# A change to a kernel

A Trainium2 kernel in raw Bass. Each change is traced through the code before it is run; then its result is given, and at the end why.

## The inputs

From the reference program:

~~~python
kernel_name = 'mk_adaln_attn_ffn_d1_seqx_r4_2db937'
~~~

The reference program's inputs, by name, type and shape:

~~~text
x: float32 [32, 64, 1024]
cond_128: float32 [32, 128]
fside_S_0: float32 [64]
L0_cond_W0: float32 [128, 128]
L0_cond_b0: float32 [128]
L0_cond_W1: float32 [128, 128]
L0_cond_b1: float32 [128]
L0_cond_W2: float32 [128, 8]
L0_cond_b2: float32 [8]
L0_cond_weight: float32 [8, 64, 64, 1]
L0_cond_bias_k: float32 [8, 64]
L0_attn_w_attn: float32 [3072, 1024]
L0_attn_w_proj: float32 [1024, 1024]
L0_attn_adapter_wte: float32 [10, 1024]
L0_attn_gating: float32 [1]
L0_cond2_weight: float32 [64, 16, 9]
L0_cond2_c_weight: float32 [64, 128]
L0_ffn_W_base: float32 [1024, 1024]
L0_ffn_b_base: float32 [1024]
L0_ffn_W_router: float32 [8, 1024]
L0_ffn_A: float32 [8, 16, 1024]
L0_ffn_B: float32 [8, 1024, 16]
~~~

## The kernel

This version passes the check below. Parts that the changes do not touch are left out, as marked.

~~~python
from contextlib import ExitStack
import numpy as np
import concourse.bass as bass
from concourse import mybir
F32 = mybir.dt.float32
F32R = mybir.dt.float32r
U32 = mybir.dt.uint32
ALU = mybir.AluOpType
ACT = mybir.ActivationFunctionType
AX = mybir.AxisListType.X
ds = bass.ds
P = 128
NB, NC, L = 32, 64, 1024
TOK = NB * NC
HD = 32
GH = P // HD
NG = L // P
UT = 512
NU = TOK // UT
UB = UT // NC
UP = UB // 2
KC = L // P
NP = NB // 2
NA = 10
NE, RANK = 8, 16
NM = 8
OB = NC * NM // P
TAPS, CG = 9, 16
KW = 2 * NC + 2 * NA
PH = 8
CONV = NC // CG
NF = L + NE * RANK + NE
# ... lines 33 to 36 left out
Q_, K_, V_ = 0, 1, 2
# ... lines 38 to 40 left out
def wait(eng, sem, value):
    if not isinstance(value, int) or value > 0:
        eng.wait_ge(sem, value)
def split_passes(hi_l, lo_l, hi_r, lo_r):
    return ((hi_l, hi_r), (hi_l, lo_r), (lo_l, hi_r))
class Space:
    def __init__(self, nc, prefix, at):
        self.nc, self.prefix, self.at = nc, prefix, at
    def take(self, name, shape, dt=F32):
        t = self.nc.alloc_sbuf_tensor_at(f"{self.prefix}_{name}", shape, dt, offset=self.at)
        self.at += -(-int(np.prod(shape[1:])) * 4 // 32) * 32
        return t
# ... lines 53 to 55 left out
def mixing(nc, ctx, d, psum, z, z_f, ctx_dram, first_weights, at):
# ... lines 57 to 60 left out
    sb = Space(nc, "m", at).take
    def sem(name):
        return ctx.enter_context(nc.semaphore(name))
# ... lines 64 to 88 left out
    ctx_out = sem("m_ctx_out")
# ... lines 90 to 107 left out
    NCONST = 4
# ... lines 109 to 116 left out
    def sync(sp):
# ... lines 118 to 128 left out
        sp.dma_start(ctx_dram.rearrange("a (b o) -> (a b) o", o=NC), ctx_bias[:]).then_inc(ctx_out, 16)
# ... lines 130 to 134 left out
    def tensor(pe):
# ... lines 136 to 149 left out
        for n in range(OB):
            for b in range(2):
                mm = pe.matmul(agg_psum[n // 2][NC * b:NC * (b + 1), 256 * (n % 2):256 * (n % 2 + 1)],
                               mixw[:, n * NC:(n + 1) * NC], att_sel[:, b, :, :].rearrange("p o i -> p (o i)"),
                               start=True, stop=True)
            if n % 2:
                mm.then_inc(agg_mm, 1)
# ... lines 157 to 162 left out
        def turn(it):
            for j in range(NX):
# ... lines 165 to 169 left out
                for c in range(KC):
                    mm = pe.matmul(zbank[j][c // 4][:, (c % 4) * P:(c % 4 + 1) * P],
# ... lines 172 to 174 left out
                mm.then_inc(z_mm[j], 1)
# ... lines 176 to 185 left out
    def scalar(act):
# ... lines 187 to 193 left out
        for b in range(2):
            agg_copy(lambda o, i: act.activation(o, i, ACT.Copy), 0, b).then_inc(agg_copied, 1)
        for n in range(1, OB, 2):
            act.wait_ge(aggb_mm, n + 1)
            bias_copy(lambda o, i: act.activation(o, i, ACT.Copy), n).then_inc(aggb_copied[1], 1)
        def split_weights():
            act.wait_ge(w_in, 16)
            for x in (K_, Q_, V_):
                act.activation(whi[:, :, x, :], wst[:, :, x, :], ACT.Copy).then_inc(w_hi[x], 1)
        def turn(it):
            for j in range(NX):
                act.wait_ge(z_sum[j], it + 1)
                act.activation(z_place(z, it, j, 0, 0, KC), zt[j][:], ACT.Copy).then_inc(z_hi[j], 1)
# ... lines 207 to 217 left out
    def vector(dve):
# ... lines 219 to 227 left out
        dve.tensor_scalar(att[:], bank[0][0:NB, 128:128 + NM], stat[:, 0:1], None, ALU.subtract).then_inc(soft, 1)
# ... lines 229 to 233 left out
        dve.tensor_scalar(att_wide[:], att[:].rearrange("b (a k) -> b a k", a=1).broadcast_to([NB, P // NM, NM]),
                          stat[:, 2:3], None, ALU.mult).then_inc(soft, 1)
        dve.wait_ge(att_turned, 1)
        dve.tensor_tensor(
            att_sel[:],
            bank[1][:, 0:NB].rearrange("p (i b a) -> p b a i", b=2, a=1).broadcast_to([P, 2, P // NM, NP]),
            pick.rearrange("p (b o a) -> p b o a", b=1, a=1).broadcast_to([P, 2, P // NM, NP]), ALU.mult
# ... lines 241 to 250 left out
        def split_weights(names):
            for x in names:
                dve.wait_ge(w_hi[x], 1)
                dve.tensor_tensor(wlo[:, :, x, :], wst[:, :, x, :], whi_f[:, :, x, :], ALU.subtract
# ... lines 255 to 258 left out
        def turn(it):
            for j in range(NX):
# ... lines 261 to 263 left out
                for half in range(2):
                    z = dve.tensor_tensor(
                        zt[j][:, 4 * half:4 * half + 4, :],
                        zbank[j][half][:].rearrange("p (c t) -> p c t", t=P),
                        aggb[:, ds((it * NX + j) * P, P)].rearrange("p (a t) -> p a t", a=1).broadcast_to([P, 4, P]),
# ... lines 269 to 274 left out
        turns(dve, turn, lambda: split_weights((K_,)))
        make_lo(NP // NX - 1, NX - 1)
        split_weights((Q_, V_))
    return (sync, gpsimd, tensor, scalar, vector), ctx_out, z_sum, z_lo_dve, z_lo_pool
def program(nc, d, psum, z, zbase, y_dram, x1_dram, ctx_dram, weights, out):
    wst, whi, wlo, whi_f, w_in, w_hi, w_lo = weights
    bank = [psum[:, 512 * i:512 * (i + 1)] for i in range(8)]
    with ExitStack() as ctx:
        def sem(name):
# ... lines 284 to 305 stand in the diff
        wte2_parts = wte2[:, 0:KC * 2 * NA].rearrange("p (c b a) -> p c b a", b=2, a=NA)
# ... lines 307 to 313 stand in the diff
        attn = Space(nc, "a", both.at)
        sb = attn.take
# ... lines 316 to 326 left out
        vbd = sb("vbd", [P, UP, 2, 2, 2 * HD])
# ... lines 328 to 333 left out
        aT = sb("aT", [P, UT], F32R)
        akv = sb("akv", [2 * NA, 2 * P])
        avbd = sb("avbd", [P, P], F32R)
        avs = sb("avs", [P, P])
        avh = sb("avh", [P, P], F32R)
        asel = sb("asel", [2 * NA, P])
        afold = sb("afold", [2 * NA, NA])
# ... lines 341 to 353 stand in the diff
        lg = sb("lg", [P, NE])
        top = sb("top", [P, 8])
# ... lines 356 to 370 stand in the diff
        score_slots = psum[:, 0:2 * UP * SW].rearrange("p (j c) -> p j c", c=SW)
        AKT, AVS = 2 * P, 3 * P
        AR = GH * NA
        bF, bC, bP, bT = psum[:, 0:3 * 512], psum[:, 3 * 512:5 * 512], psum[:, 5 * 512:7 * 512], psum[:, 7 * 512:8 * 512]
        CW = 388
        cuts = [(512 * i, CW * i, min(CW * (i + 1), NF)) for i in range(3)]
        HID = 512 * 2 + L - 2 * CW
# ... lines 378 to 381 left out
        mm_done = {Q_: sem("a_q_mm"), K_: sem("a_k_mm"), V_: sem("a_v_mm")}
        turned = {Q_: sem("a_q_turned"), K_: sem("a_k_turned")}
        rotated = {Q_: sem("a_q_rotated"), K_: sem("a_k_rotated")}
# ... lines 385 to 389 left out
        scores = sem("a_scores")
# ... lines 391 to 400 left out
        ashifted = sem("a_ashifted")
# ... lines 402 to 405 left out
        aprobs = sem("a_aprobs")
# ... lines 407 to 418 left out
        y_copied = sem("a_y_copied")
        y_out = sem("a_y_out")
        NCONST, NCLEAR, NFCONST = 10, 4, 3
        fconsts = sem("f_consts")
# ... lines 423 to 435 stand in the diff
        x_in = sem("f_x_in")
        proj_mm = sem("f_proj_mm")
# ... lines 438 to 444 stand in the diff
        c_hi = sem("f_c_hi")
        c_lo = sem("f_c_lo")
# ... lines 447 to 461 left out
        parts, ctx_out, z_sum, z_lo_dve, z_lo_pool = mixing(
            nc, ctx, d, psum, z, z[:, :, :, :, :].bitcast(F32), ctx_dram, weights, adapters_at)
# ... lines 464 to 469 left out
            return isinstance(g, int) and g == 0 and u == 0
        def last(g):
# ... lines 472 to 480 stand in the diff
            wait_z(sp, NU)
# ... lines 482 to 497 stand in the diff
            def load_x(p):
                wait(sp, x1_set, p)
                sp.dma_start(xt[:], d["x"][ds(p * 2, 2)].rearrange("b c l -> (b c) l")).then_inc(x_in, 16)
            def early(u):
                if u == 1:
                    sp.wait_ge(mm_done[V_], NU * (NG - 1) + 1)
# ... lines 504 to 515 stand in the diff
                if not first(g, u):
                    store_y(*((g, u - 1) if u else (g - 1, NU - 1)))
                if u == 2 and not last(g):
                    for x in (Q_, K_, V_):
                        sp.wait_ge(w_lo[x], g + 1)
                    sp.dma_start(wst[:], d["wqkvT"][ds(g + 1, 1)].rearrange("a p k x c -> p (a k) x c")
                                 ).then_inc(w_in, 16)
            def put_aside(p):
                sp.wait_ge(x1_set, p + 1)
                sp.dma_start(x1_dram[ds(p, 1)].rearrange("a t l -> (a t) l"), x1[:]).then_inc(x1_out, 16)
            def spread(p):
                sp.wait_ge(x1_out, 16 * (p + 1))
                wait(sp, conv_mm, 2 * p)
                for f in range(PH):
                    q, u = (f - TAPS // 2) % PH, int(f < TAPS // 2)
                    sp.dma_start(x8[CG * f:CG * (f + 1), :, u:u + L // PH],
                                 x1_dram[ds(p, 1)].rearrange("a (g c) (q m) -> (a c) g q m", c=CG, q=PH)[:, :, q, :]
                                 ).then_inc(x8_in, 16)
            def store_out(p):
                sp.wait_ge(out_set, p + 1)
# ... lines 536 to 558 stand in the diff
                if ahead >= 2:
                    load_x(p + 2)
# ... lines 561 to 571 stand in the diff
            mix_gpsimd(pool)
            wait_z(pool, NU)
            for t in (kbd, vbd):
# ... lines 575 to 591 stand in the diff
                pool.tensor_tensor(x1b[:].rearrange("p (m q) -> p q m", q=PH), x1[:].rearrange("p (q m) -> p q m", q=PH),
                                   bbase[:].rearrange("p (m q) -> p q m", q=PH), ALU.add).then_inc(x1b_set, 1)
# ... lines 594 to 601 stand in the diff
        @block.tensor
        def _(pe):
            mix_tensor(pe)
            def attend_scores(m, groups):
                pe.wait_ge(rotated[Q_], m + 1)
# ... lines 607 to 609 left out
                wait(pe, ashifted, m)
                pe.wait_ge(akbd_set, groups)
                pe.wait_ge(avs_set, groups)
                for s in range(UP):
                    for b in range(2):
                        for t in range(2):
                            heads = slice(2 * HD * t, 2 * HD * (t + 1))
                            at = (s % 2) * SW
                            mm = pe.matmul(bS[2 * t + s // 2][NC * b:NC * b + NC, at:at + KW],
                                           qr[heads, (2 * s + b) * NC:(2 * s + b + 1) * NC],
                                           kbd[heads, 2 * s + b, :], start=True, stop=True)
                            if s == UP - 1 and b == 1:
                                mm.then_inc(scores, 1)
            def attend_transposes(m):
                pe.wait_ge(aprobs, 2 * m + 2)
# ... lines 625 to 629 left out
                for t, dst in enumerate(bPT):
                    pe.wait_ge(probs, 2 * m + t + 1)
                    for j in range(4):
                        tr = pe.transpose(dst[:, j * P:(j + 1) * P],
# ... lines 634 to 649 stand in the diff
            def turn_adapter(g):
                pe.wait_ge(akv_copied, g + 1)
                pe.matmul(bAD[:, AVS:AVS + P], asel[:], akv[:, P:2 * P], start=True, stop=True)
                pe.matmul(bAD[:, AKT:AKT + NA], akv[:, 0:P], afold[:], start=True, stop=True).then_inc(ak_tr, 1)
            def project_qkv(x, dst, g, u):
                pe.wait_ge(w_lo[x], g + 1)
                for c in range(KC):
                    if x == V_ and u == 0 and c == KC // 2:
                        turn_adapter(g)
                    for i, (w, zs) in enumerate(split_passes(whi, wlo, z[:, u, 0, c, :], z[:, u, 1, c, :])):
                        mm = pe.matmul(dst, w[:, c, x, :], zs,
                                       start=(c == 0 and i == 0), stop=(c == KC - 1 and i == 2))
                mm.then_inc(mm_done[x], 1)
            def turn_values(m):
                pe.wait_ge(vT_copied, m + 1)
                for i in range(UP):
                    tr = pe.transpose(bV[:, i * P:(i + 1) * P], vT[:, i * P:(i + 1) * P], ident[:])
                tr.then_inc(v_tr, 1)
            def project_adapter(g, n):
                pe.wait_ge(wte_lo, 1)
                pe.wait_ge(w_lo[V_], g + 1)
                wait(pe, ashifted, n)
                for c in range(KC):
                    for i, w in enumerate((whi, wlo)):
                        mm = pe.matmul(bAD[:, 0:2 * P], wte2[:, c * 2 * NA:c * 2 * NA + P],
                                       w[:, c, K_:V_ + 1, :].rearrange("p x c -> p (x c)"),
                                       start=(c == 0 and i == 0), stop=(c == KC - 1 and i == 1))
                mm.then_inc(akv_mm, 1)
            def unit_step(g, u):
# ... lines 679 to 683 left out
                if not att:
                    for j in range(2):
                        pe.wait_ge(z_sum[j], NP // UP)
# ... lines 687 to 689 left out
                wait(pe, turned[K_], n)
                project_qkv(K_, bK, g, u)
                wait(pe, turned[Q_], n)
                project_qkv(Q_, bQ, g, u)
# ... lines 694 to 698 left out
                project_qkv(V_, bV, g, u)
                if att:
                    attend_values(n - 1, groups)
            def project_out(p, c0, c1):
                if c0 == 0:
# ... lines 704 to 710 stand in the diff
                if c1 == KC:
                    mm.then_inc(proj_mm, 1)
            def convolve(p):
                pe.wait_ge(x8_in, 16 * PH * (p + 1))
                wait(pe, conv_set, 2 * p)
                for b in range(2):
                    for g in range(CONV):
                        for j in range(2):
                            o = 512 * b + P * g
                            mm = pe.matmul(bC[:, o:o + P], x8[:, CONV * b + g, j:j + P], toep[:, g, j, :],
                                           start=(j == 0), stop=(j == 1))
# ... lines 722 to 728 stand in the diff
                    for k in columns:
# ... lines 730 to 736 stand in the diff
                        if c == KC - 1 and i == 2 and k == 1:
                            mm.then_inc(ffn_mm, 1)
# ... lines 739 to 742 left out
            def low_rank(p):
# ... lines 744 to 746 left out
                for k in (2, 0, 1):
                    at, n0, n1 = cuts[k]
                    n1 = min(n1, L)
                    for h, w in split_passes(hwThi, hwTlo, loraBhi, loraBlo):
                        mm = pe.matmul(bF[:, at:at + n1 - n0], h[:], w[:, n0:n1],
                                       start=False, stop=True, skip_group_check=True)
                    if k != 0:
                        mm.then_inc(lora_mm, 1)
# ... lines 755 to 786 stand in the diff
                        turn_hidden(p)
                    for c in range(KC):
                        last_layer(p, (k,), c)
                if ahead == 1:
                    convolve(p + 1)
                low_rank(p)
            for p in range(NP):
                pair_step(p, min(3, NP - 1 - p))
        @block.scalar
        def _(act):
# ... lines 797 to 799 left out
            act.activation(wte2_parts[:, :, 0, :], wte[:], ACT.Copy).then_inc(wte_hi, 1)
            def split_hi(x, g, n):
                act.wait_ge(w_in, 16 * g + 16)
                wait(act, mm_done[x], n)
                if x != Q_:
                    wait(act, akv_mm, g)
                act.activation(whi[:, :, x, :], wst[:, :, x, :], ACT.Copy).then_inc(w_hi[x], 1)
            def attend_exp(m):
# ... lines 808 to 810 left out
                act.wait_ge(ashifted, m + 1)
                act.activation(atmp[:], atmp[:], ACT.Exp, scale=ASCALE).then_inc(aexped, 1)
            def attend_copies(m):
                act.wait_ge(a_tr, m + 1)
                wait(act, y_mm, m)
                act.activation(aT[:], bAT[:], ACT.Copy).then_inc(aT_copied, 1)
                for t, src in enumerate(bPT):
                    act.wait_ge(p_tr, 2 * m + t + 1)
                    act.activation(pT[t][:].rearrange("p s q -> p (s q)"), src[:], ACT.Copy).then_inc(pT_copied, 1)
# ... lines 820 to 826 stand in the diff
                    act.wait_ge(wp_in, 16 * KC)
                    act.activation(wphi[:, c, :], wp_raw[:, c, :], ACT.Copy).then_inc(wp_hi, 1)
# ... lines 829 to 840 stand in the diff
                    act.wait_ge(conv_set, 2 * p + b + 1)
                    act.activation(chi[:, :, NC * b:NC * (b + 1)], ct[:, :, NC * b:NC * (b + 1)], ACT.Copy
                                   ).then_inc(c_hi, 1)
            def route_and_copy(p):
# ... lines 845 to 848 left out
                act.activation(hwThi[:], bT[:, 0:P], ACT.Copy).then_inc(hwT_hi, 1)
            def unit_step(g, u):
                n = NU * g + u
# ... lines 852 to 857 stand in the diff
                    cp = act.activation(kbd[HD * h:HD * (h + 1), :, h % 2 * NC:(h % 2 + 1) * NC],
                                        kr[HD * h:HD * (h + 1), :].rearrange("p (b k) -> p b k", k=NC), ACT.Copy)
                cp.then_inc(kbd_set, 1)
                if refill(g, u):
                    split_hi(K_, g + 1, n + 1)
                if u == 0:
                    act.wait_ge(akv_mm, g + 1)
                    wait(act, ak_tr, g)
# ... lines 866 to 875 stand in the diff
                    act.wait_ge(ak_tr, g + 1)
                    wait(act, scores, 2 * n)
                    for h in range(GH):
                        at = 2 * NC + h % 2 * NA
                        cp = act.activation(kbd[HD * h:HD * (h + 1), :, at:at + NA],
                                            bAD[HD * h:HD * (h + 1), AKT:AKT + NA].rearrange("p (b a) -> p b a", b=1)
                                            .broadcast_to([HD, UB, NA]), ACT.Copy)
                    cp.then_inc(akbd_set, 1)
                act.wait_ge(mm_done[V_], n + 1)
                wait(act, v_tr, n)
                act.activation(vT[:], bV[:], ACT.Copy).then_inc(vT_copied, 1)
                if refill(g, u):
                    split_hi(V_, g + 1, n + 1)
# ... lines 889 to 892 left out
                for b in range(2):
                    for h in range(2):
                        cp = act.activation(
                            vbd[NC * h:NC * (h + 1), :, b, :, HD * h:HD * (h + 1)],
# ... lines 897 to 921 stand in the diff
                    split_conv(p + 1)
            for p in range(NP):
                pair_step(p, min(3, NP - 1 - p))
        @block.vector
        def _(dve):
# ... lines 927 to 929 left out
            dve.memset(x8[P // 2:P, :, L // PH:L // PH + 1], 0.0).then_inc(edges, 1)
            dve.wait_ge(wte_hi, 1)
            dve.tensor_tensor(wte2_parts[:, :, 1, :], wte[:], wte2_parts[:, :, 0, :].bitcast(F32), ALU.subtract
                              ).then_inc(wte_lo, 1)
            def split_lo(x, g, n):
                dve.wait_ge(w_hi[x], g + 1)
                wait(dve, mm_done[x], n)
                if x != Q_:
                    wait(dve, akv_mm, g)
                dve.tensor_tensor(wlo[:, :, x, :], wst[:, :, x, :], whi_f[:, :, x, :], ALU.subtract
                                  ).then_inc(w_lo[x], 1)
            def rotate(x, src, dst, n, used, count):
                tab = [t[:].rearrange("p (a k) -> p a k", a=1).broadcast_to([P, UB, NC]) for t in (cosT, sinT)]
                i = 0 if x == K_ else 2
                dve.wait_ge(mm_done[x], n + 1)
                wait(dve, rotated[Q_ if x == K_ else K_], n if x == K_ else n + 1)
                for s, c in used:
                    wait(dve, s, c)
                dve.tensor_tensor(dst[:].rearrange("p (b k) -> p b k", k=NC),
                                  src[:].rearrange("p (b k) -> p b k", k=NC), tab[0], ALU.mult).then_inc(rot_step, 1)
                dve.stream_shuffle(rot[:], src[:], HALF_SWAP).then_inc(turned[x], 1)
                dve.wait_ge(turned[x], n + 1)
# ... lines 952 to 954 left out
                dve.tensor_tensor(dst[:], dst[:], rot[:], ALU.add).then_inc(rotated[x], 1)
            def attend_softmax(m):
                maskb = mask[:].rearrange("p (a b k) -> p a b k", a=1, b=1).broadcast_to([P, UP, 2, NC])
                def spread(t, k):
                    return stat[:, t, k, :].rearrange("p (a b) -> p a b", b=1).broadcast_to([P, 8, NC])
                def aspread(k):
                    return astat[:, k, :].rearrange("p (a b) -> p a b", b=1).broadcast_to([P, UP * GH, NA])
                for t in range(2):
                    dve.wait_ge(scores, 2 * m + t + 1)
# ... lines 964 to 970 left out
                    dve.tensor_tensor(prob[t][:], prob[t][:], spread(t, 0), ALU.subtract).then_inc(shifted, 1)
# ... lines 972 to 974 left out
                wait(dve, aprobs, 2 * m)
                dve.tensor_tensor(atmp[:].rearrange("p (j h) a -> p j h a", h=2), asrc,
                                  aspread(0).rearrange("p (j h) a -> p j h a", h=2), ALU.subtract).then_inc(ashifted, 1)
                for t in range(2):
# ... lines 979 to 983 left out
                    dve.tensor_tensor(prob[t][:], prob[t][:], spread(t, 2), ALU.mult).then_inc(probs, 1)
# ... lines 985 to 997 left out
                dve.wait_ge(aprob_hi, m + 1)
                dve.tensor_tensor(parts[:, 1], flat, parts[:, 0].bitcast(F32), ALU.subtract).then_inc(aprobs, 1)
# ... lines 1000 to 1017 stand in the diff
                wait(dve, x1b_set, p)
                wait(dve, x1_out, 16 * p)
                dve.tensor_tensor(x1[:].rearrange("p (q m) -> p m q", q=PH), bP.rearrange("p (m q) -> p m q", q=PH),
                                  xt[:].rearrange("p (m q) -> p m q", q=PH), ALU.add).then_inc(x1_set, 1)
# ... lines 1022 to 1034 stand in the diff
                                      ).then_inc(c_lo, 1)
            def router(p):
                base = ROUTE_ALL * p
                count = [0]
                def then(ins):
                    ins.then_inc(route, 1)
                    count[0] += 1
                    dve.wait_ge(route, base + count[0])
                dve.wait_ge(hidden_mm, p + 1)
                dve.tensor_copy(lg[:], bF[:, HID + P:HID + P + NE]).then_inc(route, 1)
                count[0] += 1
                then(dve.max(top[:], bF[:, HID + P:HID + P + NE]))
                dve.tensor_tensor(rs[:, 0:1], top[:, 1:2], top[:, 0:1], ALU.subtract).then_inc(route, 1)
                count[0] += 1
                assert count[0] == ROUTE_EXP
# ... lines 1050 to 1056 left out
                for k in range(2):
                    then(dve.tensor_scalar(we[:, k, :], iota[:], rs[:, 4 + k:5 + k], rs[:, 6 + k:7 + k],
                                           ALU.is_equal, ALU.mult))
                then(dve.tensor_tensor(we[:, 2, :], we[:, 0, :], we[:, 1, :], ALU.add))
                assert count[0] == ROUTE_ALL
                wait(dve, hw_tr, p)
                dve.tensor_tensor(hw[:].rearrange("p (e r) -> p e r", r=RANK),
                                  bF[:, HID:HID + P].rearrange("p (e r) -> p e r", r=RANK),
                                  we[:, 2, :].rearrange("p (e a) -> p e a", a=1).broadcast_to([P, NE, RANK]),
# ... lines 1066 to 1068 left out
                dve.tensor_tensor(hwTlo[:], bT[:, 0:P], hwThi[:].bitcast(F32), ALU.subtract).then_inc(hwT_set, 1)
            def finish(p):
# ... lines 1071 to 1073 left out
                dve.tensor_tensor(osb[:, 2 * CW:L], bF[:, 1024:HID], x1b[:, 2 * CW:L], ALU.add).then_inc(hidden_free, 1)
                dve.wait_ge(lora_mm, 2 * p + 2)
                dve.tensor_tensor(osb[:, 0:2 * CW].rearrange("p (a c) -> p a c", a=2),
                                  bF[:, 0:1024].rearrange("p (a c) -> p a c", a=2)[:, :, 0:CW],
                                  x1b[:, 0:2 * CW].rearrange("p (a c) -> p a c", a=2), ALU.add).then_inc(out_set, 1)
            def unit_step(g, u):
                n = NU * g + u
# ... lines 1081 to 1088 stand in the diff
                    split_lo(Q_, g + 1, n + 1)
                    split_lo(V_, g + 1, n + 1)
                if u == 0:
                    dve.wait_ge(akbd_set, g + 1)
                    wait(dve, avbd_set, g)
                    dve.tensor_tensor(avs[:], bAD[:, AVS:AVS + P], amask[:], ALU.mult).then_inc(avs_set, 1)
                    dve.wait_ge(avs_set, g + 1)
                    dve.tensor_scalar(avh[:], avs[:], alow[:, 0:1], None, ALU.mult).then_inc(avh_set, 1)
# ... lines 1097 to 1123 stand in the diff
                    finish(p)
                if ahead >= 1:
                    convolved(p + 1)
                if ahead < 2:
                    finish(p)
                if ahead >= 2:
                    residual(p + 2)
            for p in range(NP):
                pair_step(p, min(3, NP - 1 - p))
ROUTE_EXP, ROUTE_ALL = 3, 12
def build(nc, d, out):
    y_dram = nc.dram_tensor("y_scratch", (NP, P, NG, P), F32).ap()
    ctx_dram = nc.dram_tensor("ctx_scratch", (1, TOK), F32).ap()
    x1_dram = nc.dram_tensor("x1_scratch", (NP, P, L), F32).ap()
    with ExitStack() as ctx:
        psum = ctx.enter_context(nc.psum_tensor("psum", [P, 8 * 512], F32))
        zbase = -(-nc.sbuf_base // 32) * 32
# ... lines 1141 to 1145 left out
        w_his = {x: ctx.enter_context(nc.semaphore(f"w_hi_set{x}")) for x in (Q_, K_, V_)}
        w_los = {x: ctx.enter_context(nc.semaphore(f"w_lo_set{x}")) for x in (Q_, K_, V_)}
        weights = (wst, whi, wlo, whi[:, :, :, :].bitcast(F32), w_in, w_his, w_los)
        program(nc, d, psum, z, zbase, y_dram, x1_dram, ctx_dram, weights, out)
def constants():
    theta = (1.0 / 10000.0 ** (np.arange(0, HD, 2, dtype=np.float32) / HD)).astype(np.float32)
# ... lines 1152 to 1155 left out
    row, part = np.arange(P) % (GH * NA), np.arange(P) // (GH * NA)
    return {
        "asel": ((row[None, :] % NA == np.arange(2 * NA)[:, None] % NA) & (part < 3)[None, :]).astype(np.float32),
        "afold": np.tile(np.eye(NA, dtype=np.float32), (2, 1)),
        "alow": (part == 2)[:, None].astype(np.float32),
        "amask": ((row[:, None] // NA == np.arange(P)[None, :] // HD) & (part < 3)[:, None]).astype(np.float32),
# ... lines 1162 to 1165 left out
        "iota": np.tile(np.arange(NE, dtype=np.float32), (P, 1)),
    }
def layouts(v):
    w = v["L0_cond2_weight"]
    toep = np.zeros((P, CONV, 2, P), np.float32)
    for g in range(CONV):
# ... lines 1172 to 1177 left out
    last = np.concatenate([v["L0_ffn_W_base"], v["L0_ffn_A"].reshape(NE * RANK, L), v["L0_ffn_W_router"]], 0)
# ... lines 1179 to 1210 left out
~~~

## The check

Each version is built for the chip and then run in the instruction-level simulator with its race detector on. The run must end, and the outputs must be finite and agree with the reference within bounds. A version can fail by a data race, a semaphore race, a deadlock, NaN or inf, wrong values, a read of memory that it has not written, or a refusal by the build. The simulator fills memory that was never written with NaN and refuses most reads of bytes that still belong to an earlier tile.

## Change 1, to the kernel above

~~~diff
--- before.py
+++ after.py
@@ -284,22 +284,29 @@
             return ctx.enter_context(nc.semaphore(name))
         Z = 2 * KC * UT * 4
         front = Space(nc, "f", zbase)
+        def alias(name, t, shape):
+            return Space(nc, "f", t.manual_sbuf_range[0]).take(name, shape, F32R)
         wp_raw = front.take("wp_raw", [P, KC, L])
+        wplo = alias("wplo", wp_raw, [P, KC, L])
         wphi = front.take("wphi", [P, KC, L], F32R)
-        wplo = front.take("wplo", [P, KC, L], F32R)
-        wfhi = front.take("wfhi", [P, KC, NF], F32R)
-        wflo = front.take("wflo", [P, KC, NF], F32R)
-        over = Space(nc, "f", zbase)
+        over = Space(nc, "f", front.at)
+        front.at += Z
+        wfhi = [front.take(f"wfhi{i}", [P, NF], F32R) for i in range(KC - 1)]
+        front.at = zbase + NU * Z
+        wf_raw = [front.take(f"wf_raw{i}", [P, NF]) for i in range(KC)]
+        wflo = [alias(f"wflo{i}", raw, [P, NF]) for i, raw in enumerate(wf_raw)]
+        wfhi.append(front.take(f"wfhi{KC - 1}", [P, NF], F32R))
         yst = over.take("yst", [P, KC, P])
         yhi = over.take("yhi", [P, KC, P], F32R)
         ylo = over.take("ylo", [P, KC, P], F32R)
         xt = over.take("xt", [P, L])
         x1 = over.take("x1", [P, L])
-        raw0 = Space(nc, "f", over.at).take("wf_raw0", [P, NF])
         x1b = over.take("x1b", [P, L])
         osb = over.take("osb", [P, L])
         ct = over.take("ct", [P, KC, P])
-        assert over.at == zbase + Z
+        assert over.at == zbase + 3 * Z
+        y_hi_lo = [(yhi, ylo)] * NP
+        y_hi_lo[1] = tuple(alias(f"y{part}_next", w[KC - 1], [P, KC, P]) for part, w in (("hi", wfhi), ("lo", wf_raw)))
         adapters_at = zbase + NU * Z + 3 * KC * 3 * P * 4
         adapters = Space(nc, "a", adapters_at)
         wte2 = adapters.take("wte2", [P, KC * 2 * NA + P - 2 * NA], F32R)
@@ -307,7 +314,7 @@
         adapters.at = max(adapters.at, front.at)
         both = Space(nc, "", adapters.at)
         ident = both.take("ident", [P, P])
-        loraB = both.take("loraB", [P, L])
+        bbase = both.take("bbase", [P, L])
         toep = both.take("toep", [P, CONV, 2, P])
         iota = both.take("iota", [P, NE])
         x8 = both.take("x8", [P, 2 * CONV, L // PH + 1])
@@ -341,13 +348,13 @@
         alow = sb("alow", [P, 1])
         amask = sb("amask", [P, P])
         ysb = sb("ysb", [P, UT])
+        NCTX = 2
+        ctxb = [sb(f"ctxb{i}", [P, P]) for i in range(NCTX)]
         pairs = Space(nc, "f", both.at)
         sb = pairs.take
-        raw2 = Space(nc, "f", both.at).take("wf_raw2", [P, NF])
         chi = sb("chi", [P, KC, P], F32R)
         clo = sb("clo", [P, KC, P], F32R)
         assert pairs.at == both.at + UB * GH * NC * 4
-        raw1 = sb("wf_raw1", [P, NF])
         hw = sb("hw", [P, P])
         hwThi = sb("hwThi", [P, P], F32R)
         hwTlo = sb("hwTlo", [P, P], F32R)
@@ -356,15 +363,10 @@
         topi = sb("topi", [P, 8], U32)
         rs = sb("rs", [P, 8])
         we = sb("we", [P, 3, NE])
-        ctxb = sb("ctxb", [P, TOK])
-        bbase = sb("bbase", [P, L])
+        loraB = sb("loraB", [P, L])
         loraBhi = sb("loraBhi", [P, L], F32R)
         loraBlo = sb("loraBlo", [P, L], F32R)
         assert attn.at <= nc.sbuf_usable_end and pairs.at <= nc.sbuf_usable_end
-        NST = 3
-        wf_raw = [raw0[:], raw1[:], raw2[:]]
-        PL = 5
-        WF_DVE = (2, 5, 7)
         bS, bY, bQ, bK, bV = bank[0:4], bank[4], bank[5], bank[6], bank[7]
         bAT, bPT, bAD = bS[0], bS[1:3], bS[3]
         SW = 2 * P
@@ -423,13 +425,11 @@
         edges = sem("f_edges")
         wp_in = sem("f_wp_in")
         wp_hi = sem("f_wp_hi")
-        wp_lo_pool = sem("f_wp_lo_pool")
-        wp_lo_dve = sem("f_wp_lo_dve")
-        wf_in = [sem(f"f_wf_in{i}") for i in range(NST)]
+        wp_lo = sem("f_wp_lo")
+        wf_in = [sem(f"f_wf_in{i}") for i in range(KC)]
         wf_hi_set = sem("f_wf_hi")
-        wf_lo_pool = sem("f_wf_lo_pool")
-        wf_lo_dve = sem("f_wf_lo_dve")
-        ctxb_in = sem("f_ctxb_in")
+        wf_lo = sem("f_wf_lo")
+        ctxb_in = [sem(f"f_ctxb_in{i}") for i in range(NCTX)]
         y_in = sem("f_y_in")
         y_hi = sem("f_y_hi")
         y_lo = sem("f_y_lo")
@@ -438,7 +438,7 @@
         x1_set = sem("f_x1_set")
         x1b_set = sem("f_x1b_set")
         x1_out = sem("f_x1_out")
-        bbase_in = sem("f_bbase_in")
+        loraB_in = sem("f_loraB_in")
         x8_in = sem("f_x8_in")
         conv_mm = sem("f_conv_mm")
         conv_set = sem("f_conv_set")
@@ -472,9 +472,10 @@
             return isinstance(g, int) and g == NG - 1
         def refill(g, u):
             return u == NU - 1 and not last(g)
-        def wf_lo_count(i):
-            made = [k for k in range(i + 1) if (k in WF_DVE) == (i in WF_DVE)]
-            return (wf_lo_dve if i in WF_DVE else wf_lo_pool), len(made)
+        def y_free(p):
+            return {1: 0, 2: 1}.get(p, p)
+        def y_bank(m):
+            return bY if m < NG * NU - 1 else bV
         @block.sync
         def _(sp):
             mix_sync(sp)
@@ -482,16 +483,18 @@
             for dst, src in ((wte, "wteT"), (cosT, "cos"), (sinT, "sin"), (mask, "mask"), (ident, "ident"),
                              (gate, "gate"), (asel, "asel"), (amask, "amask"), (afold, "afold"), (alow, "alow")):
                 sp.dma_start(dst[:], d[src]).then_inc(consts, 16)
-            for dst, src in ((iota, "iota"), (loraB, "loraB"), (toep, "toep")):
+            for dst, src in ((iota, "iota"), (bbase, "bbase"), (toep, "toep")):
                 sp.dma_start(dst[:], d[src]).then_inc(fconsts, 16)
             def store_y(g, u):
                 sp.wait_ge(y_copied, NU * g + u + 1)
                 sp.dma_start(y_dram[u * UP:(u + 1) * UP, :, ds(g, 1), :].rearrange("i p a t -> p i (a t)"),
                              ysb[:].rearrange("p (i t) -> p i t", i=UP)).then_inc(y_out, 16)
             def load_wf(i):
-                if i >= NST:
-                    sp.wait_ge(*wf_lo_count(i - NST))
-                sp.dma_start(wf_raw[i % NST], d["wffnT"][i]).then_inc(wf_in[i % NST], 16)
+                sp.dma_start(wf_raw[i][:], d["wffnT"][i]).then_inc(wf_in[i], 16)
+            def load_ctx(p):
+                if p >= NCTX:
+                    sp.wait_ge(conv_set, 2 * (p - NCTX + 1))
+                sp.dma_start(ctxb[p % NCTX][:], ctx_dram[:, ds(p * P, P)].broadcast_to([P, P])).then_inc(ctxb_in[p % NCTX], 16)
             def load_y(p):
                 wait(sp, y_lo, p)
                 sp.dma_start(yst[:], y_dram[ds(p, 1)].rearrange("a p k t -> p (a k) t")).then_inc(y_in, 16)
@@ -504,12 +507,16 @@
                     for c in range(KC):
                         sp.dma_start(wp_raw[:, c, :], d["wprojT"][c]).then_inc(wp_in, 16)
                 if u == NU - 1:
-                    sp.wait_ge(wp_lo_pool, PL)
+                    sp.wait_ge(mm_done[V_], NU * NG - 1)
                     sp.wait_ge(y_out, 16 * (NU * (NG - 1) + 1))
                     load_y(0)
                     load_x(0)
-                    sp.wait_ge(wp_lo_dve, KC - PL)
                     load_wf(0)
+                    load_wf(1)
+                    sp.wait_ge(ctx_out, 16)
+                    for p in range(NCTX):
+                        load_ctx(p)
+                    load_y(1)
             def unit_step(g, u):
                 if last(g):
                     early(u)
@@ -536,23 +543,17 @@
                 sp.dma_start(out[ds(p * 2, 2)].rearrange("b c l -> (b c) l"), osb[:]).then_inc(stored, 16)
             for n in range(NG * NU):
                 unit_step(n // NU, n % NU)
-            sp.wait_ge(scores, 2 * NG * NU)
-            for i in range(1, NST + 1):
+            for i in range(2, KC - 1):
+                sp.wait_ge(mm_done[V_], NU * NG)
                 load_wf(i)
-            load_y(1)
-            for i in range(NST + 1, 2 * NST):
-                load_wf(i)
+            load_y(2)
             put_aside(0)
-            load_wf(2 * NST)
+            load_x(1)
+            spread(0)
+            sp.wait_ge(proj_mm, 2)
+            load_wf(KC - 1)
             store_y(NG - 1, NU - 1)
-            sp.wait_ge(ctx_out, 16)
-            sp.dma_start(ctxb[:], ctx_dram.broadcast_to([P, TOK])).then_inc(ctxb_in, 16)
-            spread(0)
-            load_wf(KC - 1)
-            load_x(1)
-            sp.wait_ge(y_out, 16 * NG * NU)
-            sp.dma_start(bbase[:], d["bbase"]).then_inc(bbase_in, 16)
-            load_y(2)
+            sp.dma_start(loraB[:], d["loraB"]).then_inc(loraB_in, 16)
             put_aside(1)
             spread(1)
             def pair_step(p, ahead):
@@ -561,11 +562,14 @@
                 if ahead >= 3:
                     load_y(p + 3)
                 store_out(p)
+                if p + NCTX < NP:
+                    load_ctx(p + NCTX)
                 if ahead >= 2:
                     put_aside(p + 2)
                     spread(p + 2)
             for p in range(NP):
                 pair_step(p, min(3, NP - 1 - p))
+            sp.wait_ge(y_out, 16 * NG * NU)
             sp.wait_ge(stored, 16 * NP)
         @block.gpsimd
         def _(pool):
@@ -575,17 +579,6 @@
                 pool.memset(t[:], 0.0).then_inc(cleared, 1)
             for t in (wte2, aprob):
                 pool.memset(t[:].bitcast(F32), 0.0).then_inc(cleared, 1)
-            pool.wait_ge(mm_done[V_], NU * NG - 1)
-            for c in range(PL):
-                pool.wait_ge(wp_hi, c + 1)
-                pool.tensor_tensor(wplo[:, c, :], wp_raw[:, c, :], wphi[:, c, :].bitcast(F32), ALU.subtract
-                                   ).then_inc(wp_lo_pool, 1)
-            for i in range(KC):
-                if i not in WF_DVE:
-                    pool.wait_ge(wf_hi_set, i + 1)
-                    pool.tensor_tensor(wflo[:, i, :], wf_raw[i % NST], wfhi[:, i, :].bitcast(F32), ALU.subtract
-                                       ).then_inc(wf_lo_pool, 1)
-            pool.wait_ge(fconsts, 16 * NFCONST)
             def add_bias(p):
                 pool.wait_ge(x1_set, p + 1)
                 wait(pool, out_set, p)
@@ -594,8 +587,7 @@
             def pair_step(p, ahead):
                 if ahead >= 1:
                     add_bias(p + 1)
-            pool.wait_ge(wf_lo_pool, KC - len(WF_DVE))
-            pool.wait_ge(bbase_in, 16)
+            pool.wait_ge(aprobs, 2 * NG * NU)
             add_bias(0)
             for p in range(NP):
                 pair_step(p, min(3, NP - 1 - p))
@@ -634,16 +626,17 @@
                                           prob[t][:, 2 * j:2 * j + 2, :].rearrange("p h k -> p (h k)"), ident[:])
                     tr.then_inc(p_tr, 1)
             def attend_values(m, groups):
+                y = y_bank(m)
                 pe.wait_ge(aT_copied, m + 1)
                 pe.wait_ge(avbd_set, groups)
                 wait(pe, y_copied, m)
-                pe.matmul(bY[:], avbd[:], aT[:], start=True, stop=True)
+                pe.matmul(y[:], avbd[:], aT[:], start=True, stop=True)
                 pe.wait_ge(vbd_set, m + 1)
                 pe.wait_ge(pT_copied, 2 * m + 2)
                 for s in range(UP):
                     for b in range(2):
                         for hp in range(2):
-                            mm = pe.matmul(bY[2 * HD * hp:2 * HD * (hp + 1), (2 * s + b) * NC:(2 * s + b + 1) * NC],
+                            mm = pe.matmul(y[2 * HD * hp:2 * HD * (hp + 1), (2 * s + b) * NC:(2 * s + b + 1) * NC],
                                            vbd[:, s, b, hp, :], pT[hp][:, s, NC * b:NC * b + NC],
                                            start=False, stop=True, skip_group_check=True)
                 mm.then_inc(y_mm, 1)
@@ -704,7 +697,9 @@
                     pe.wait_ge(y_lo, p + 1)
                     wait(pe, x1_set, p)
                 for c in range(c0, c1):
-                    for i, (y, w) in enumerate(split_passes(yhi, ylo, wphi, wplo)):
+                    if p == 0:
+                        pe.wait_ge(wp_lo, c + 1)
+                    for i, (y, w) in enumerate(split_passes(*y_hi_lo[p], wphi, wplo)):
                         for n in range(2):
                             mm = pe.matmul(bP[:, n * 512:(n + 1) * 512], y[:, c, :], w[:, c, n * 512:(n + 1) * 512],
                                            start=(c == 0 and i == 0), stop=(c == KC - 1 and i == 2))
@@ -722,7 +717,7 @@
                     mm.then_inc(conv_mm, 1)
             def last_layer(p, columns, c):
                 if isinstance(p, int) and p == 0:
-                    pe.wait_ge(*wf_lo_count(c))
+                    pe.wait_ge(wf_lo, c + 1)
                 if c == 0:
                     pe.wait_ge(c_lo, 2 * (p + 1))
                 for i, (a, w) in enumerate(split_passes(chi, clo, wfhi, wflo)):
@@ -730,7 +725,7 @@
                         if c == 0 and i == 0:
                             wait(pe, bank_free[k], p)
                         at, n0, n1 = cuts[k]
-                        mm = pe.matmul(bF[:, at:at + n1 - n0], a[:, c, :], w[:, c, n0:n1],
+                        mm = pe.matmul(bF[:, at:at + n1 - n0], a[:, c, :], w[c][:, n0:n1],
                                        start=(c == 0 and i == 0), stop=(c == KC - 1 and i == 2))
                         if c == KC - 1 and i == 2 and k == 2:
                             mm.then_inc(hidden_mm, 1)
@@ -755,32 +750,32 @@
             for n in range(NG * NU):
                 unit_step(n // NU, n % NU)
             m = NG * NU - 1
+            pe.wait_ge(turned[Q_], NG * NU)
+            pe.wait_ge(turned[K_], NG * NU)
+            project_out(0, 0, KC)
             attend_scores(m, NG)
             turn_values(m)
-            pe.wait_ge(turned[Q_], NG * NU)
-            pe.wait_ge(turned[K_], NG * NU)
-            pe.wait_ge(wp_lo_pool, PL)
-            pe.wait_ge(wp_lo_dve, KC - PL)
-            project_out(0, 0, KC)
+            project_out(1, 0, 6)
             attend_transposes(m)
+            project_out(1, 6, KC)
             attend_values(m, NG)
-            project_out(1, 0, 6)
             pe.wait_ge(fconsts, 16 * NFCONST)
-            pe.wait_ge(y_copied, NG * NU)
-            pe.wait_ge(ashifted, NG * NU)
             pe.wait_ge(edges, 2)
             convolve(0)
-            project_out(1, 6, KC)
+            project_out(2, 0, 2)
             def pair_step(p, ahead):
                 if ahead >= 2:
                     for c in range(KC):
                         last_layer(p, (2, 0, 1), c)
-                    project_out(p + 2, 0, 3)
+                    c0, c1, c2 = (2, 5, 7) if p == 0 else (0, 3, 5)
+                    project_out(p + 2, c0, c1)
+                    if p == 0:
+                        pe.wait_ge(y_copied, NG * NU)
                     turn_hidden(p)
-                    project_out(p + 2, 3, 5)
+                    project_out(p + 2, c1, c2)
                     low_rank(p)
                     convolve(p + 1)
-                    project_out(p + 2, 5, KC)
+                    project_out(p + 2, c2, KC)
                     return
                 for k in (2, 0, 1):
                     if k == 1:
@@ -820,7 +815,7 @@
             def y_copy(m):
                 act.wait_ge(y_mm, m + 1)
                 wait(act, y_out, 16 * m)
-                act.activation(ysb[:], bY[:], ACT.Copy).then_inc(y_copied, 1)
+                act.activation(ysb[:], y_bank(m)[:], ACT.Copy).then_inc(y_copied, 1)
             def wproj_hi(c0, c1):
                 for c in range(c0, c1):
                     act.wait_ge(mm_done[V_], NU * (NG - 1) + 2)
@@ -829,12 +824,14 @@
             def wffn_hi(i0, i1):
                 for i in range(i0, i1):
                     act.wait_ge(mm_done[V_], NU * NG)
-                    act.wait_ge(wf_in[i % NST], 16 * (i // NST + 1))
-                    act.activation(wfhi[:, i, :], wf_raw[i % NST], ACT.Copy).then_inc(wf_hi_set, 1)
+                    act.wait_ge(wf_in[i], 16)
+                    act.activation(wfhi[i][:], wf_raw[i][:], ACT.Copy).then_inc(wf_hi_set, 1)
             def split_y(p):
                 act.wait_ge(y_in, 16 * (p + 1))
-                wait(act, proj_mm, p)
-                act.activation(yhi[:], yst[:], ACT.Copy).then_inc(y_hi, 1)
+                wait(act, proj_mm, y_free(p))
+                if p == 1:
+                    act.wait_ge(mm_done[V_], NU * NG)
+                act.activation(y_hi_lo[p][0][:], yst[:], ACT.Copy).then_inc(y_hi, 1)
             def split_conv(p):
                 wait(act, ffn_mm, p)
                 for b in range(2):
@@ -852,6 +849,11 @@
                 att = not first(g, u)
                 if att:
                     attend_exp(n - 1)
+                if last(g) and u == 2:
+                    wproj_hi(0, 6)
+                if last(g) and u == NU - 1:
+                    split_y(0)
+                    wproj_hi(6, KC)
                 act.wait_ge(rotated[K_], n + 1)
                 wait(act, scores, 2 * n)
                 for h in range(GH):
@@ -866,10 +868,6 @@
                     act.activation(akv[:], bAD[0:2 * NA, 0:2 * P], ACT.Copy).then_inc(akv_copied, 1)
                 if att:
                     attend_copies(n - 1)
-                if last(g) and u == 2:
-                    wproj_hi(0, 4)
-                if last(g) and u == NU - 1:
-                    split_y(0)
                 if refill(g, u):
                     split_hi(Q_, g + 1, n + 1)
                 if u == 0:
@@ -897,25 +895,22 @@
                             bV[NC * b:NC * (b + 1), :].rearrange("p (s a h e) -> p s a h e", s=UP, a=2, h=2)[:, :, :, h, :],
                             ACT.Copy)
                 cp.then_inc(vbd_set, 1)
-                if last(g) and u == 2:
-                    wproj_hi(4, KC)
             for n in range(NG * NU):
                 unit_step(n // NU, n % NU)
-            wffn_hi(0, 1)
             m = NG * NU - 1
+            split_y(1)
+            wffn_hi(0, 4)
             attend_exp(m)
-            wffn_hi(1, 4)
+            split_y(2)
+            wffn_hi(4, KC - 1)
             attend_copies(m)
-            split_y(1)
             y_copy(m)
-            wffn_hi(4, KC - 1)
-            act.wait_ge(y_out, 16 * NG * NU)
-            act.wait_ge(fconsts, 16 * NFCONST)
+            split_conv(0)
+            wffn_hi(KC - 1, KC)
+            act.wait_ge(loraB_in, 16)
             act.activation(loraBhi[:], loraB[:], ACT.Copy).then_inc(lora_hi, 1)
-            wffn_hi(KC - 1, KC)
-            split_conv(0)
             def pair_step(p, ahead):
-                if ahead >= 2:
+                if ahead >= 2 and p > 0:
                     split_y(p + 2)
                 route_and_copy(p)
                 if ahead >= 1:
@@ -1000,18 +995,18 @@
                 dve.tensor_copy(parts[:, 2], parts[:, 0].bitcast(F32)).then_inc(aprobs, 1)
             def wproj_lo(c0, c1):
                 for c in range(c0, c1):
-                    dve.wait_ge(mm_done[V_], NU * NG - 1)
                     dve.wait_ge(wp_hi, c + 1)
                     dve.tensor_tensor(wplo[:, c, :], wp_raw[:, c, :], wphi[:, c, :].bitcast(F32), ALU.subtract
-                                      ).then_inc(wp_lo_dve, 1)
+                                      ).then_inc(wp_lo, 1)
             def wffn_lo(i):
                 dve.wait_ge(wf_hi_set, i + 1)
-                dve.tensor_tensor(wflo[:, i, :], wf_raw[i % NST], wfhi[:, i, :].bitcast(F32), ALU.subtract
-                                  ).then_inc(wf_lo_dve, 1)
+                dve.tensor_tensor(wflo[i][:], wf_raw[i][:], wfhi[i][:].bitcast(F32), ALU.subtract).then_inc(wf_lo, 1)
             def split_y(p):
                 dve.wait_ge(y_hi, p + 1)
-                wait(dve, proj_mm, p)
-                dve.tensor_tensor(ylo[:], yst[:], yhi[:].bitcast(F32), ALU.subtract).then_inc(y_lo, 1)
+                wait(dve, proj_mm, y_free(p))
+                if p == 1:
+                    dve.wait_ge(mm_done[V_], NU * NG)
+                dve.tensor_tensor(y_hi_lo[p][1][:], yst[:], y_hi_lo[p][0][:].bitcast(F32), ALU.subtract).then_inc(y_lo, 1)
             def residual(p):
                 dve.wait_ge(proj_mm, p + 1)
                 dve.wait_ge(x_in, 16 * (p + 1))
@@ -1022,13 +1017,14 @@
             def convolved(p):
                 wait(dve, c_lo, 2 * p)
                 wait(dve, ffn_mm, p)
+                dve.wait_ge(ctxb_in[p % NCTX], 16 * (p // NCTX + 1))
                 for b in range(2):
                     tokens = slice(NC * b, NC * (b + 1))
                     dve.wait_ge(conv_mm, 2 * p + b + 1)
                     dve.tensor_tensor(
                         ct[:, :, tokens].rearrange("p q (g o) -> p g q o", g=CONV),
                         bC[:, 512 * b:512 * (b + 1)].rearrange("p (g q o) -> p g q o", g=CONV, q=PH),
-                        ctxb[:, ds(p * P + b * NC, NC)].rearrange("p (g a o) -> p g a o", g=CONV, a=1)
+                        ctxb[p % NCTX][:, b * NC:(b + 1) * NC].rearrange("p (g a o) -> p g a o", g=CONV, a=1)
                         .broadcast_to([P, CONV, PH, CG]), ALU.add).then_inc(conv_set, 1)
                     dve.wait_ge(c_hi, 2 * p + b + 1)
                     dve.tensor_tensor(clo[:, :, tokens], ct[:, :, tokens], chi[:, :, tokens].bitcast(F32), ALU.subtract
@@ -1081,8 +1077,6 @@
                 if not first(g, u):
                     attend_softmax(n - 1)
                 rotate(K_, bK, kr, n, ((kbd_set, n),), n)
-                if last(g) and u == NU - 1:
-                    wproj_lo(PL, KC - 1)
                 rotate(Q_, bQ, qr, n, ((scores, 2 * n),), n)
                 if refill(g, u):
                     split_lo(K_, g + 1, n + 1)
@@ -1097,27 +1091,29 @@
                     dve.wait_ge(avh_set, g + 1)
                     wait(dve, y_mm, n)
                     dve.tensor_tensor(avbd[:], avs[:], avh[:].bitcast(F32), ALU.subtract).then_inc(avbd_set, 1)
+                if last(g) and u == 2:
+                    wproj_lo(0, 4)
                 if last(g) and u == NU - 1:
-                    wproj_lo(KC - 1, KC)
                     split_y(0)
+                    wproj_lo(4, KC)
             for n in range(NG * NU):
                 unit_step(n // NU, n % NU)
+            split_y(1)
+            for i in range(4):
+                wffn_lo(i)
+            residual(0)
             attend_softmax(NG * NU - 1)
-            wffn_lo(WF_DVE[0])
-            residual(0)
-            split_y(1)
-            wffn_lo(WF_DVE[1])
+            split_y(2)
+            residual(1)
             dve.wait_ge(fconsts, 16 * NFCONST)
-            dve.wait_ge(ctxb_in, 16)
-            dve.wait_ge(wp_lo_dve, KC - PL)
             convolved(0)
-            wffn_lo(WF_DVE[2])
-            residual(1)
+            for i in range(4, KC):
+                wffn_lo(i)
             dve.wait_ge(y_out, 16 * NG * NU)
             dve.wait_ge(lora_hi, 1)
             dve.tensor_tensor(loraBlo[:], loraB[:], loraBhi[:].bitcast(F32), ALU.subtract).then_inc(lora_lo, 1)
             def pair_step(p, ahead):
-                if ahead >= 2:
+                if ahead >= 2 and p > 0:
                     split_y(p + 2)
                 router(p)
                 if ahead >= 2:
~~~

### Trace

1. Hunks in order.
- Front layout: `wplo` aliases `wp_raw`; `over` moves to 2Z; `wfhi` becomes seven tiles at 3Z plus one after `wf_raw[0..7]` at 4Z; `wflo[i]` aliases `wf_raw[i]`; `y_hi_lo[1]` aliases `wfhi[7]` and `wf_raw[7]`.
- `both`: `bbase` takes the place of `loraB`.
- `attn`: two `ctxb` tiles are added. `pairs` loses the raws, `ctxb` and `bbase`, and gains `loraB`.
- Semaphores: `wp_lo`, `wf_lo`, eight `wf_in`, two `ctxb_in`, `loraB_in`; `bbase_in` goes.
- `y_free` and `y_bank` are new.
- SP: `bbase` joins `fconsts`; `load_ctx` is new; early loads and the tail are reordered.
- Pool: the splits go, as do the `fconsts` and `bbase_in` waits; an `aprobs` wait arrives.
- PE: the last y goes to `bV`; `project_out` moves earlier; two waits before `convolve(0)` go.
- ACT and DVE: the splits move earlier.

2. Front addresses. Z = 2·8·512·4 = 32768 and NU = 4. `wp_raw` is 0..Z, `wphi` Z..2Z. `over` holds eight tiles of 4096, so it ends at 3Z and the assert holds. NF = 1160, so a row is 4640 bytes; seven `wfhi` take 32480, under Z. After 4Z, `wf_raw` takes 37120 and `wfhi[7]` ends at 41760. The three weight tiles take 36864, then `wte2` takes 1072. `adapters.at = max(adapters.at, front.at)` therefore gives 4Z+41760, against 172544 = 4Z+41472 before: 288 bytes more. `attn` grows by 1312 bytes in all; its total cannot be formed from the printed lines.

3. Are the z units free when overwritten? Unit 0 takes `wp_raw` after `mm_done[V_]` 29; unit 1 takes `wphi` after 30; unit 2 takes `yst` and `xt` after `sp.wait_ge(mm_done[V_], NU * NG - 1)` = 31; unit 3 takes `wfhi` after 32. `load_wf(0)` and `load_wf(1)` cover bytes 0..9280 past 4Z, which is `wst` if it is allocated first (lines 1141 to 1145 are left out). With V of unit 30 done, PE has already waited on every `w_lo` of group 7, so `wst` is dead. Loads 2..6 wait for 32, when `whi` and `wlo` are dead too.

4. In-place splits: `wplo` over `wp_raw` at chunk c comes after `dve.wait_ge(wp_hi, c + 1)`, so ACT has read that chunk. Element maps onto the same element. `wflo` likewise follows `wf_hi_set`.

5. The alternate y pair: `yhi_next` lies on `wfhi[7]`, `ylo_next` on `wf_raw[7]`. Both writers wait for `mm_done[V_]` 32, which ends use of `wlo` and `wte2`. The reader is `project_out(1)`; `load_wf(7)` follows `sp.wait_ge(proj_mm, 2)`. `split_y(2)` reuses the main pair after `proj_mm` 1, `split_y(3)` after 3. That holds.

6. Can the tail deadlock? SP in `early(3)` blocks in `load_y(1)` on `y_lo` 1. ACT gives `y_hi` 1 in unit 31 after `attend_exp(30)`, DVE gives `y_lo` after its rotations; neither needs the store of n=30, since `y_copy(30)` needs only 30 stores. PE's `project_out(0)` needs `wp_lo` 8: ACT's `wproj_hi(6, KC)` comes before its wait on `v_tr`. `project_out(1)` needs `x1_set` 1, and DVE's `residual(0)` precedes the last softmax. `load_wf(7)` needs `proj_mm` 2, which needs no `wf_hi_set` beyond 7. ACT's `split_conv(0)` precedes `wffn_hi(7)`, while DVE's `convolved(0)` precedes `wffn_lo(4)`. No cycle.

7. Bank 7: the last y matmul writes `bV` before `pe.wait_ge(vbd_set, m + 1)`. ACT's `vbd` copies read that bank. The write follows `aT_copied` 32, and ACT, a strict FIFO by the Trainium skill's PSUM page, issues that copy after the `vbd` copies of unit 31. `turn_hidden(0)` writes `bT`, the same bank, after `pe.wait_ge(y_copied, NG * NU)`.

8. Banks 3 and 4 in `convolve(0)` lose `ashifted` 32 and `y_copied` 32. Bank 4's last reader is `y_copy(30)`, covered by the wait on `y_copied` 31 in `attend_values(31)`. Bank 3's last DVE reads precede `aprobs` 64 and `probs` 64, which `attend_transposes` awaits. Banks 5 and 6 for `project_out(0)` are guarded by `turned` 32.

9. `y_dram`: the mid-tail `y_out` wait moved. `load_y(0..3)` read unit 0 only, stored by count 29. `load_y(4)` waits for `y_lo` 4, produced by `split_y(3)` in DVE's pair step 1, after `dve.wait_ge(y_out, 16 * NG * NU)`. Closed. `project_out(2)` covers 0..2, 2..5, 5..7, 7..8.

10. `ctxb`: slot p%2 is reloaded after `conv_set` 2(p−1); the reader waits for 16·(p//2+1). One load is in flight per slot. The `pairs` tiles end near 22.3 KB past `both.at`, while the tiles known before `ysb` already pass that, so neither `ysb` nor `ctxb` is hit. `loraB` is loaded after `y_copied` 32, when attention is over.

11. `bbase`: who orders its write before its first read? The write is `for dst, src in ((iota, "iota"), (bbase, "bbase"), (toep, "toep"))`, signalled on `fconsts`, 48 in all. The reader is Pool's `add_bias(0)`. Its printed waits are `aprobs` 64, `x1_set` 1 and `out_set` 0. Both Pool waits that could name the load, `fconsts` and `bbase_in`, are removed.

12. Does another engine carry the order? `x1_set` 1 comes from DVE's `residual(0)`, which waits `proj_mm` 1 and `x_in` 16. `aprobs` 64 comes from `attend_softmax(31)`. DVE's `dve.wait_ge(fconsts, 16 * NFCONST)` stands after both, and after `residual(1)`. PE's `fconsts` wait stands after `attend_values(31)`, later than the `proj_mm` 1 and the scores that feed those signals. ACT's wait was removed. So `add_bias(0)` has no printed path from `fconsts`. `add_bias(1)` waits on `x1_set` 2, also before DVE's wait, but its `out_set` 1 comes from DVE's `finish(0)`, after that wait.

13. Might the shared SP queue close it, as `load_x(0)` is issued after `bbase`? The Trainium skill's DMA page says completion is not FIFO per issuing engine and that the full semaphore count is what shows landing. `x_in` counts another transfer. The load is old by then and its data would normally be there, so values would be right, but the write and the read remain unordered. The left-out openings of DVE and ACT (927 to 929, 797 to 799) could hold a wait; none is printed.

14. Weighing: layout, aliases, banks and the tail's progress hold. The one fault found is the `bbase` DMA write against Pool's read, missing on every schedule since no increment of `fconsts` reaches Pool in time. The forecast is a data race report; the doubt is whether the detector credits queue order on SP.

Verdict before the run: it fails with a data race (chance of passing: 27 in 100).

### Result

The version passed the check. It also gave the right result on a Trainium2 chip.

## Why change 1 passed

A near version deadlocked:

~~~text
DeadlockException: Deadlock detected!
simulate(): machine quiescent with 31 timeline(s) still parked — deadlock:
  core 0 I-11978: parked on SemWait { wait: SyncWait { sync_type: semaphore, id: 175, ant_name: Some("f_x1b_set"), wait_mode: sem_ge_imm, wait_value: Some(1), wait_reg: None }, receive_overhead_ns: 11 }
  core 0 I-339: parked on SemWait { wait: SyncWait { sync_type: semaphore, id: 174, ant_name: Some("f_x1_set"), wait_mode: sem_ge_imm, wait_value: Some(2), wait_reg: None }, receive_overhead_ns: 0 }
[cut]
~~~

From that version to this one (the hunks that bear on the fault; 14 others are left out):

~~~diff
--- before.py
+++ after.py
@@ -285,13 +285,16 @@
         Z = 2 * KC * UT * 4
         front = Space(nc, "f", zbase)
+        def alias(name, t, shape):
+            return Space(nc, "f", t.manual_sbuf_range[0]).take(name, shape, F32R)
         wp_raw = front.take("wp_raw", [P, KC, L])
-        wplo = Space(nc, "f", zbase).take("wplo", [P, KC, L], F32R)
+        wplo = alias("wplo", wp_raw, [P, KC, L])
         wphi = front.take("wphi", [P, KC, L], F32R)
         over = Space(nc, "f", front.at)
         front.at += Z
-        wfhi = front.take("wfhi", [P, KC, NF], F32R)
-        wflo = front.take("wflo", [P, KC, NF], F32R)
-        last_hi = Space(nc, "f", front.at - 2 * KC * NF * 4 + (KC - 1) * NF * 4)
-        last_lo = Space(nc, "f", front.at - NF * 4)
+        wfhi = [front.take(f"wfhi{i}", [P, NF], F32R) for i in range(KC - 1)]
+        front.at = zbase + NU * Z
+        wf_raw = [front.take(f"wf_raw{i}", [P, NF]) for i in range(KC)]
+        wflo = [alias(f"wflo{i}", raw, [P, NF]) for i, raw in enumerate(wf_raw)]
+        wfhi.append(front.take(f"wfhi{KC - 1}", [P, NF], F32R))
         yst = over.take("yst", [P, KC, P])
         yhi = over.take("yhi", [P, KC, P], F32R)
@@ -299,14 +302,10 @@
         xt = over.take("xt", [P, L])
         x1 = over.take("x1", [P, L])
-        early_raw = Space(nc, "f", over.at)
-        raw0, raw1 = (early_raw.take(f"wf_raw{i}", [P, NF]) for i in range(2))
         x1b = over.take("x1b", [P, L])
         osb = over.take("osb", [P, L])
         ct = over.take("ct", [P, KC, P])
-        assert over.at == zbase + 3 * Z and early_raw.at <= over.at
-        yhi_next = last_hi.take("yhi_next", [P, KC, P], F32R)
-        ylo_next = last_lo.take("ylo_next", [P, KC, P], F32R)
-        yhi_of = lambda p: yhi_next if p == 1 else yhi
-        ylo_of = lambda p: ylo_next if p == 1 else ylo
+        assert over.at == zbase + 3 * Z
+        y_hi_lo = [(yhi, ylo)] * NP
+        y_hi_lo[1] = tuple(alias(f"y{part}_next", w[KC - 1], [P, KC, P]) for part, w in (("hi", wfhi), ("lo", wf_raw)))
         adapters_at = zbase + NU * Z + 3 * KC * 3 * P * 4
         adapters = Space(nc, "a", adapters_at)
@@ -316,5 +315,5 @@
         both = Space(nc, "", adapters.at)
         ident = both.take("ident", [P, P])
-        loraB = both.take("loraB", [P, L])
+        bbase = both.take("bbase", [P, L])
         toep = both.take("toep", [P, CONV, 2, P])
         iota = both.take("iota", [P, NE])
@@ -491,5 +484,5 @@
                              (gate, "gate"), (asel, "asel"), (amask, "amask"), (afold, "afold"), (alow, "alow")):
                 sp.dma_start(dst[:], d[src]).then_inc(consts, 16)
-            for dst, src in ((iota, "iota"), (loraB, "loraB"), (toep, "toep")):
+            for dst, src in ((iota, "iota"), (bbase, "bbase"), (toep, "toep")):
                 sp.dma_start(dst[:], d[src]).then_inc(fconsts, 16)
             def store_y(g, u):
@@ -600,6 +588,5 @@
                 if ahead >= 1:
                     add_bias(p + 1)
-            pool.wait_ge(wf_lo, 6)
-            pool.wait_ge(bbase_in, 16)
+            pool.wait_ge(aprobs, 2 * NG * NU)
             add_bias(0)
             for p in range(NP):
@@ -1119,11 +1100,9 @@
                 unit_step(n // NU, n % NU)
             split_y(1)
-            wffn_lo(0)
-            wffn_lo(1)
+            for i in range(4):
+                wffn_lo(i)
             residual(0)
             attend_softmax(NG * NU - 1)
             split_y(2)
-            wffn_lo(2)
-            wffn_lo(3)
             residual(1)
             dve.wait_ge(fconsts, 16 * NFCONST)
@@ -1131,4 +1110,5 @@
             for i in range(4, KC):
                 wffn_lo(i)
+            dve.wait_ge(y_out, 16 * NG * NU)
             dve.wait_ge(lora_hi, 1)
             dve.tensor_tensor(loraBlo[:], loraB[:], loraBhi[:].bitcast(F32), ALU.subtract).then_inc(lora_lo, 1)
~~~

The riskiest place is Pool's `add_bias(0)`, whose waits were replaced. Its `x1b_set` increment lets DVE's `residual(1)` start, through `wait(dve, x1b_set, p)`. Its new wait, `pool.wait_ge(aprobs, 2 * NG * NU)`, closes no cycle with that, because `attend_softmax(NG * NU - 1)` stands before `residual(1)` on DVE.

The near version had `pool.wait_ge(wf_lo, 6)`. Before `residual(1)` DVE made only `wffn_lo(0)` to `wffn_lo(3)`, so `wf_lo` stood at 4, and the rest came in `for i in range(4, KC)` after it. Pool and DVE waited for each other: the message names `f_x1b_set` at 1, and `f_x1_set` at 2 is a further waiter (likely SP or PE). There `raw0` lay on the bytes of `x1b` and the start of `osb`, and `raw1` on `osb` and `ct`; giving each `wf_raw` its own bytes outside `over` removes the need for Pool to wait on `wf_lo`.

`bbase` is ordered too, likely by `x_in`. SP issues it before `load_x(0)`, and both move 128 partitions, so 16 engines each. The Trainium skill's DMA page says each engine's semaphore increment lands only after every earlier write from that engine. `dve.wait_ge(x_in, 16 * (p + 1))` in `residual(0)` precedes `x1_set` 1, on which Pool waits. No run isolates this path: not run.

The trace in hindsight. Step 13 went wrong. It quoted that completion is not FIFO per issuing engine and that the full count shows landing, and assumed that `x_in`, counting another transfer, says nothing of `bbase`. The same page states the strongly ordered increment, and its warning concerns a later DMA that uses fewer engines than the earlier one. Here both sides have 128 partitions, so all 16 engines post. Step 12 found the link from `x_in` to `x1_set` 1 and then dropped it. It is right that no printed wait on `fconsts` reaches Pool in time, but the "missing on every schedule" that step 14 draws from that is false.

Step 6 declared no cycle without visiting Pool: it never set `wait(dve, x1b_set, p)` in `residual(1)` against `add_bias(0)`, which is the cycle that stopped the near version. The printed DVE order, softmax before `residual(1)`, closes it. Step 10's comparison of the `pairs` tiles with those before `ysb` was asserted without a sum. The recounts in steps 2 and 3 hold.

To carry over. When a wait on a DMA is dropped, check whether a later DMA from the same queue, using all the same engines, is awaited on the reader's path. When a Pool wait is replaced, check where its producer stands relative to the consumer of Pool's own increment.
